# A change to a kernel

A Trainium2 kernel in raw Bass. Each change is traced through the code before it is run; then its result is given, and at the end why.

## The inputs

From the reference program:

~~~python
kernel_name = 'mk_macaron_d1_jaxref_r4_9d5a06'
~~~

The reference program's inputs, by name, type and shape:

~~~text
L0_attn_x: float32 [4, 1024, 256]
L0_attn_lnq_s: float32 [256]
L0_attn_lnq_b: float32 [256]
L0_attn_Wq: float32 [256, 1024]
L0_attn_bq: float32 [1024]
L0_attn_lnk_s: float32 [256]
L0_attn_lnk_b: float32 [256]
L0_attn_Wk: float32 [256, 1024]
L0_attn_bk: float32 [1024]
L0_attn_lnv_s: float32 [256]
L0_attn_lnv_b: float32 [256]
L0_attn_Wv: float32 [256, 1024]
L0_attn_bv: float32 [1024]
L0_attn_Wo: float32 [1024, 256]
L0_attn_bo: float32 [256]
L0_attn_lnm_s: float32 [256]
L0_attn_lnm_b: float32 [256]
L0_attn_W1: float32 [256, 512]
L0_attn_b1: float32 [512]
L0_attn_W2: float32 [512, 256]
L0_attn_b2: float32 [256]
L0_ffn_gate_W: float32 [256, 8]
L0_ffn_W1: float32 [8, 256, 128]
L0_ffn_b1: float32 [8, 128]
L0_ffn_W2: float32 [8, 128, 256]
L0_ffn_b2: float32 [8, 256]
L0_ffn_Ws1: float32 [256, 128]
L0_ffn_bs1: float32 [128]
L0_ffn_Ws2: float32 [128, 256]
L0_ffn_bs2: float32 [256]
L0_ffn_route_scale: float32 []
~~~

## The kernel

This version passes the check below. Parts that the changes do not touch are left out, as marked.

~~~python
from contextlib import ExitStack
import numpy as np
import concourse.bass as bass
from concourse import mybir
F32 = mybir.dt.float32
F32R = mybir.dt.float32r
U32 = mybir.dt.uint32
ALU = mybir.AluOpType
ACT = mybir.ActivationFunctionType
AX = mybir.AxisListType
P = 128
B, S, D = 4, 1024, 256
# ... lines 13 to 19 left out
BT = 512
NT = BT // P
NB = TOK // BT
# ... lines 23 to 48 left out
        self.first = Room(57, 48)
# ... lines 50 to 75 left out
def ffn_phase(nc, turns, tag, src, dst, w, tail):
# ... lines 77 to 87 left out
    if tail:
# ... lines 89 to 100 left out
        kept.update(ident=ident, b2s=b2s, mhalf=mhalf, b1=b1, gwp=gwp, rsc=rsc, iota=iota, ebase=ebase, bias=bias,
                    w1=w1_kept, w2=w2_kept, sel=sel_kept, small=rooms.small.at, last=rooms.kept.at)
# ... lines 103 to 120 left out
        res = m.sb("res", [P, NT, D], room=rooms.tail)
        zz = m.sb("zz", [P, NT, D], room=rooms.tail)
        zn = m.sb("zn", [P, NT, D], room=rooms.tail)
# ... lines 124 to 131 left out
        zrs = m.sb("zrs", [P, NT], room=rooms.small)
        zshift = m.sb("zshift", [P, NT], room=rooms.small)
        HID_BANK, GBC_BANK, ACC_BANK, AUX_BANK = 0, 2, 4, 6
    else:
# ... lines 136 to 143 left out
        res = m.sb("res", [P, NT, D], room=rooms.wide)
# ... lines 145 to 175 left out
    names = ("veps x_in xres bn stats rstd xn xT_ps xT_hi xT_lo logits neg expneg "
             "gate gpad gT_ps gst hid gelu gbc gated h_hi h_lo out res res_out padded "
             "gf gates_out gates_in0 gates_in1")
    if tail:
        names += " gate_in w1_in w2_in gw_hi w_hi rounded gw_lo w_lo b2_stack kept"
        names += " z_veps z_bn z_stats z_rs z_rstd z zn zT_ps zT_hi zT_lo zT_out z_out qkv_in v_in sel_in scaled summed qs qkv_hi qkv_lo qkv_out bias_ps bias"
# ... lines 182 to 195 left out
    STEADY = dict(up_x=0, logits=1, neg=2, choices=3, gates=4, up_gates=6, gf=6, stack=6)
    FIRST = dict(stats=1, norm=2, up_x=3, logits=4, neg=5, choices=7, gates=7, up_gates=8, stack=8) if tail else \
        dict(stats=0, norm=1, up_x=2, logits=3, neg=4, choices=6, gates=7, up_gates=8, stack=8)
# ... lines 199 to 216 left out
    def on_sync(sp):
# ... lines 218 to 258 left out
        def store_rows(i, to):
            sp.wait_ge(s["res"], i * 2 + 2)
            sp.dma_start(to, res[:]).then_inc(s["res_out"], 16)
        def store_z(i, to):
            sp.wait_ge(s["z"], i + 1)
            sp.dma_start(to, zz[:]).then_inc(s["z_out"], 16)
# ... lines 265 to 276 left out
        def body(i, par):
# ... lines 278 to 289 left out
            if has(i, -1):
                sp.wait_ge(s["res"], i * 2)
            if has(i):
                sp.dma_start(xres[:], again).then_inc(s["xres"], 16)
            if has(i, -1):
                store_rows(i - 1, to)
            if has(i, 2):
                sp.wait_ge(s["xn"], i + 2)
                sp.dma_start(xin[:, par], ahead).then_inc(s["x_in"], 16)
            if tail and has(i, -1):
                store_z(i - 1, z_to)
            if has(i, 1) and not (isinstance(i, int) and i == 0):
                gates_across(i, counts)
        def store_qkv(k):
            sp.wait_ge(s["qkv_lo"], (k + 1) * DC)
            sp.dma_start(tail["w_split"][k], qkv_s[:].bitcast(F32)).then_inc(s["qkv_out"], 16)
        if tail:
            first_loads()
        else:
            whole.mlp["sync"](sp, dict(weights=weights_back, second=second_back, rows=rows_ahead))
        body(0, 0)
        if tail:
            store_qkv(0)
            store_qkv(1)
        body(1, 1)
        if tail:
            keep_weights()
        with sp.Fori(0, (NB - 4) // 2) as it:
            body(it * 2 + 2, 0)
            body(it * 2 + 3, 1)
        body(NB - 2, 0)
        if tail:
            store_qkv(2)
        body(NB - 1, 1)
        if not tail:
            store_rows(NB - 1, rows_of(dst, NB - 1))
            sp.wait_ge(s["res_out"], NB * 16 + 16)
            sp.wait_ge(s["w1_back"], 32)
            sp.wait_ge(s["w2_back"], 16)
        return dict(store_zT_ahead=lambda: store_zT(NB - 2, zT_rows(NB - 2)),
                    store_rows=lambda: store_rows(NB - 1, rows_of(dst, NB - 1)),
                    store_z=lambda: store_z(NB - 1, rows_of(tail["z"], NB - 1)),
                    store_zT=lambda: store_zT(NB - 1, zT_rows(NB - 1)))
    def on_scalar(act):
        def normalise(to, x, rstd, shift_, counted, tiles=range(NT)):
            for t in tiles:
# ... lines 336 to 345 stand in the diff
        def qkv_hi(k, c):
            if k == 0 and c == 0:
                act.wait_ge(s["qkv_in"], 64)
                act.wait_ge(s["qs"], 1)
            if k > 0 and c == 0:
                act.wait_ge(s["qkv_out"], k * 16)
            if k == 2 and c == 0:
                act.wait_ge(s["v_in"], 16)
            act.activation(qkv_s[:, c, 0], qkv_in[:, k, c], ACT.Identity, scale=ln[:, k, c, 0:1])\
                .then_inc(s["qkv_hi"], 1)
        def bias_product(k):
            act.wait_ge(s["qkv_lo"], (k + 1) * DC)
            act.activation(qkv_in[:, k, 1], qkv_in[:, k, 1], ACT.Identity, scale=ln[:, k, 1, 1:2]).then_inc(s["scaled"], 1)
        def xt_hi(i, par, ps=aux):
            for c in range(DC):
                act.wait_ge(s["xT_ps"], i * DC + c + 1)
                act.activation(xT[:, par, c, 0], ps[:, c], ACT.Identity).then_inc(s["xT_hi"], 1)
        def gate_copy(i):
            act.wait_ge(s["gT_ps"], i + 1)
            if not on_pe(i - 1):
                act.wait_ge(s["gates_out"], (i - 2) * 16)
            act.activation(gf[EXACT:EXACT + E], up_bank(i - 1)[EXACT:EXACT + E, 0], ACT.Identity).then_inc(s["gf"], 1)
        def zt_hi(i, c, ps):
            act.wait_ge(s["zT_ps"], i * DC + c + 1)
            if c == 0:
                act.wait_ge(s["zT_out"], i * 16 + 16)
            act.activation(zT[:, c, 0], ps, ACT.Identity).then_inc(s["zT_hi"], 1)
        def hi(i, e, first):
            if e >= 3 or not first:
                act.wait_ge(s["out"], i * NE + e - 2)
            if shared(e):
                act.wait_ge(s["gelu"], i * NE + e + 1)
                from_ = act_out
            else:
                act.wait_ge(s["gated"], i * E + e)
                from_ = gated
            act.activation(hp[:, e % 3, 0], from_[:, e % 3], ACT.Identity).then_inc(s["h_hi"], 1)
        def body(i, par, first, last):
            for e in range(NE):
                act.wait_ge(s["hid"], i * NE + e + 1)
                if e >= 3 or not first:
                    act.wait_ge(s["h_lo"], i * NE + e - 2)
                act.activation(act_out[:, e % 3], hid[:, (par + e) % 2], ACT.Gelu,
                               bias=b1[:, weights_of(e):weights_of(e) + 1]).then_inc(s["gelu"], 1)
                if tail or first:
                    if e > 0:
                        hi(i, e - 1, first)
                    elif not first:
                        hi(i - 1, E, False)
                else:
                    if e == 0 and isinstance(i, int) and i == 1:
                        hi(0, E, False)
                    hi(i, e, first)
                if now("up_x", e, first) and not last:
                    xt_hi(i + 1, 1 - par, up_bank(i))
                if now("gf", e, first) and not last:
                    gate_copy(i + 1)
                if e == 4 and tail and not first:
                    z_norm(i - 1)
                if e == 7 and tail and not first:
                    zn_norm(i - 1)
                if e == 8 and tail and not first:
                    for c in range(DC):
                        zt_hi(i - 1, c, aux[:, c])
                if tail and (first or last):
                    for k, c in QKV_AT.get((first, e), ()):
                        qkv_hi(k, c)
                if tail and last and e in PRODUCTS_AT:
                    bias_product(PRODUCTS_AT[e])
        if tail:
            act.sem_inc(s["z_out"], 16)
            act.sem_inc(s["zT_out"], 16)
            act.preload_act_table(ACT.Exp)
            act.wait_ge(s["gate_in"], 64)
            act.activation(gwp[:, :, 0, :], gw_in[:].rearrange("p (c e) -> p c e", c=DC), ACT.Identity)\
                .then_inc(s["gw_hi"], 1)
            act.wait_ge(s["w1_in"], 32)
            act.activation(w1p[:, 0], w1_in[:], ACT.Identity).then_inc(s["w_hi"], 1)
            xt_hi(0, 0)
            act.wait_ge(s["sel_in"], 80)
            act.activation(b2s[:], b2_in[:], ACT.Identity).then_inc(s["rounded"], 1)
            act.activation(sel[:], sel_in[:], ACT.Identity).then_inc(s["rounded"], 1)
            act.wait_ge(s["w2_in"], 16)
            act.activation(w2p[:, 0], w2_in[:], ACT.Identity).then_inc(s["w_hi"], 1)
            act.wait_ge(s["neg"], 1)
            act.activation(nl[:], nl[:], ACT.Exp).then_inc(s["expneg"], 1)
            act.preload_act_table(ACT.Gelu)
        else:
            whole.mlp["scalar"](act, dict(xt_hi=lambda: xt_hi(0, 0)))
            act.preload_act_table(ACT.Gelu)
# ... lines 436 to 442 stand in the diff
            pool.memset(b2_in[:], 0.0)
            pool.memset(mhalf[:], -0.5)
            pool.memset(ebase[:], E_NUM)
        def pad():
            pool.memset(gpad[:], 0.0).then_inc(s["padded"], 1)
            pool.wait_ge(s["padded"], 1)
            pool.memset(gpad[:, :, 2 * E:LOW + E + 1:LOW - E], 1.0).then_inc(s["padded"], 1)
            pool.wait_ge(s["padded"], 2)
        def rstds(stats, ready, rstd, veps, powed, n, minus_mean=None):
            pool.wait_ge(ready, n)
            stand_alone(pool, turns)
            if minus_mean is not None:
                pool.tensor_scalar(minus_mean[:], stats[:, :, 0], -1.0, 0.0, ALU.mult, ALU.add)
            pool.tensor_scalar(rstd[:], stats[:, :, 1], EPS, None, ALU.add).then_inc(veps, 1)
            pool.wait_ge(veps, n)
            pool.tensor_tensor(rstd[:], rstd[:], mhalf[:], ALU.pow).then_inc(powed, 1)
        def x_rstd(i):
            rstds(mv, s["stats"], rs, s["veps"], s["rstd"], i + 1)
        def z_rstds(i, which):
            n = i * 2 + which + 1
            rstds(zmv, s["z_stats"], zrs, s["z_veps"], s["z_rs"], n, zshift)
            pool.wait_ge(s["z_rs"], n)
            pool.tensor_tensor(zshift[:], zshift[:], zrs[:], ALU.mult).then_inc(s["z_rstd"], 1)
        def expneg(i):
            pool.wait_ge(s["neg"], i + 1)
            pool.tensor_tensor(nl[:].rearrange("p t e -> p (t e)"), ebase[:],
                               nl[:].rearrange("p t e -> p (t e)"), ALU.pow).then_inc(s["expneg"], 1)
        def body(i, par, first, last):
            if first:
                x_rstd(1)
            if not last:
                expneg(i + 1)
            if tail and not first:
                z_rstds(i - 1, 0)
                z_rstds(i - 1, 1)
            if has(i, 2):
                x_rstd(i + 2)
        if tail:
            first_fills()
            pad()
            x_rstd(0)
        else:
            whole.mlp["gpsimd"](pool, dict(pad=pad, x_rstd=lambda: x_rstd(0), expneg=lambda: expneg(0)))
        over_blocks(pool, body)
        return dict(z_rstds=lambda which: z_rstds(NB - 1, which))
    def on_vector(dve):
        def norm_stats(x, t6, out, bn, stats, nbn, tiles=range(NT)):
            for t in tiles:
                o = dve.bn_stats(t6[:, t], x[:, t])
            if tiles[-1] < NT - 1:
# ... lines 493 to 587 left out
        def result(i):
# ... lines 589 to 591 left out
            for h in range(2):
                t = slice(2 * h, 2 * h + 2)
                dve.scalar_tensor_tensor(out=res[:, t], in0=acc[:, t], scalar=0.5,
                                         in1=xres[:, t], op0=ALU.mult, op1=ALU.add).then_inc(s["res"], 1)
        def z_stats(i):
            dve.wait_ge(s["res"], i * 2 + 2)
            norm_stats(res, zst6, zmv, s["z_bn"], s["z_stats"], i * 2 + 1)
        def zz_stats(i, tiles=range(NT)):
            dve.wait_ge(s["z"], i + 1)
            norm_stats(zz, zst6, zmv, s["z_bn"], s["z_stats"], i * 2 + 2, tiles)
# ... lines 602 to 614 left out
        def zt_lo(i, c, ps):
# ... lines 616 to 646 left out
        else:
# ... lines 648 to 651 left out
            whole.mlp["vector"](dve, dict(x_stats=lambda: x_stats(0, 0), x_norm=lambda: x_norm(0, 0, True),
                                          xt_lo=lambda: xt_lo(0, 0), neg_logits=lambda: neg_logits(0), gates=gates_ahead))
        def body(i, par, first, last):
            for e in range(NE):
# ... lines 656 to 686 left out
                if tail and not first:
                    if e == 2:
                        z_stats(i - 1)
                    if e == 5:
                        zz_stats(i - 1)
# ... lines 692 to 703 left out
                if tail and not first and e == 8:
                    for c in range(DC):
                        zt_lo(i - 1, c, aux[:, c])
# ... lines 707 to 721 left out
        return dict(z_stats=lambda: z_stats(NB - 1), zz_stats=lambda tiles: zz_stats(NB - 1, tiles),
                    bias=lambda ps: qkv_bias(ps, 2, LATER_BIAS),
                    zt_lo=lambda c, ps: zt_lo(NB - 1, c, ps))
    def on_tensor(pe):
# ... lines 726 to 773 left out
        def second_layer(i, e, par, first):
            if e == 0:
# ... lines 776 to 778 left out
                elif first:
                    pe.wait_ge(s["w2_back"], 16)
                    pe.wait_ge(whole.mlp["res"], NB)
                pe.wait_ge(s["gst"], i + 1)
                for t in range(NT):
                    if not first and t % 2 == 0:
                        pe.wait_ge(s["res"], i * 2 - 1 + t // 2)
# ... lines 786 to 821 left out
        def body(i, par, first, last):
            for e in range(NE):
# ... lines 824 to 851 left out
                if e == 8 and tail and not first:
# ... lines 853 to 856 left out
                    transposes(i - 1, zn, s["zn"], s["zT_ps"])
# ... lines 858 to 866 left out
        else:
            whole.mlp["tensor"](pe, dict(transposes=lambda: transposes(0, xn, s["xn"], s["xT_ps"]), logits=lambda: logits(0, 0)))
# ... lines 869 to 872 left out
        def zT_up(c, ps):
            if c == 0:
                pe.wait_ge(s["zn"], NB)
            for t in range(NT):
                o = pe.transpose(ps[:, t * P:(t + 1) * P], zn[:, t, c * P:(c + 1) * P], ident[:])
            o.then_inc(s["zT_ps"], 1)
        return dict(zT_up=zT_up, bias=later_bias)
    if tail:
        whole.ffn = dict(sync=on_sync, scalar=on_scalar, gpsimd=on_gpsimd, vector=on_vector, tensor=on_tensor)
# ... lines 882 to 897 left out
        @block.tensor
        def _(pe):
            on_tensor(pe)
def attention_phase(nc, turns, tag, w, zT, w_split, bias, att):
    PAIRS = AHD // P
    STEPS = 16
    ITER = 2 * STEPS
    NIT = B * PAIRS // 2
    LAG = 3
    QT = S // P
    NP = 4
    BLOCKS = 8
    whole = WHOLE[-1]
    kept = whole.kept
    f = whole.ffn_sems
    m = Bank(nc, whole.ctx, tag)
    rooms = Rooms()
    rooms.kept.at = kept["last"]
    ident, bsb = kept["ident"], kept["bias"]
    nmax = m.sb("nmax", [P, NP], room=rooms.kept)
    den = m.sb("den", [P, NP], room=rooms.kept)
    rden = m.sb("rden", [P, NP], room=rooms.kept)
    z_s = m.sb("z_s", [P, DC * 2, 2, BT], F32R, room=rooms.loads)
    wqk_s = m.sb("wqk_s", [P, 2, DC, 2, P], F32R, room=rooms.loads)
    wv_s = m.sb("wv_s", [P, DC, 2, 2 * P], F32R, room=rooms.xin)
    staged = m.sb("staged", [P, 2, BT], room=rooms.xin)
    v_s = m.sb("v_s", [P, 2, QT, 4, HD], F32R, room=rooms.second)
    v_b = m.sb("v_b", [P, QT, 4, HD], F32R, room=rooms.second)
    q_s = m.sb("q_s", [P, 2, 2, S], F32R, room=rooms.first)
    k_s = m.sb("k_s", [P, 2, 2, 2, S], F32R, room=rooms.first)
    pT = m.sb("pT", [P, 2, 2, QT, BT], F32R, room=rooms.wide)
    pr = m.sb("pr", [P, NP, S], room=rooms.rows)
    half = m.sb("half", [P, 2, BT], room=rooms.tail)
    ao = m.sb("ao", [P, 2, 2, BT], room=rooms.tail)
    pj = m.ps("pj", [P, BT], 0)
    ov = m.ps("ov", [P, BT], 1)
    tr = m.ps("tr", [P, 2, BT], 2)
    sc = m.ps("sc", [P, 2, S], 4)
    kept.update(last=rooms.kept.at, pj=pj)
    s = {n: m.sem(n) for n in (
        "z_in wqk_in wv_in v_in k_dup sc masked negmax exp rden normed tr tr_hi tr_lo "
        "pj staged head0_hi head1_hi v_hi first_split split pv half ov_read att att_out").split()}
    FIRST = [("K", 0), ("K", 1), ("Q", 0), ("Q", 1), ("V", 0), ("V", 1)]
    AT = {1: ("K", 0), 3: ("K", 1), 5: ("Q", 0), 9: ("Q", 1),
# ... lines 942 to 948 stand in the diff
    AHEAD = len(FIRST) + sum(x is not None for x in PLAN_FIRST) - PER
    PAIR_UP, QUERIES_UP = STEPS, STEPS + 10
    def plan(it):
        return PLAN_FIRST if isinstance(it, int) and it == 0 else PLAN
    def among(pieces, kind):
        return sum(x is not None and (x[0] == "V") == (kind == "V") for x in pieces)
    def before(it, k):
        ahead = len(FIRST) if isinstance(it, int) and it == 0 else it * PER + AHEAD
        return ahead + sum(x is not None for x in plan(it)[:k])
    def alike(it, k, kind):
        if isinstance(it, int) and it == 0:
            return among(FIRST, kind) + among(PLAN_FIRST[:k], kind)
        return it * (4 if kind == "V" else 8) + 4 + among(PLAN[:k], kind)
    def keys_up(it, slot):
        return 1 + next(k for k in range(slot * STEPS, ITER) if plan(it)[k] == ("K", 1))
    def ends(it):
        return isinstance(it, int) and it == NIT - 1
    def slot_of(it, k):
        n = len(FIRST) if isinstance(it, int) and it == 0 else AHEAD
        return (n + sum(x is not None for x in plan(it)[:k])) % 2
    def piece_at(it, k):
        return plan(it)[k] and not (ends(it) and k >= STEPS) and (*plan(it)[k], before(it, k), slot_of(it, k))
    def values_bank(v, last):
        return pj if last and v[2] == -1 else ov
    def over_iterations(eng, body):
        body(0, True, False)
        with eng.Fori(1, NIT - 1) as it:
            body(it, False, False)
        body(NIT - 1, False, False)
        body(NIT, False, True)
    def steps(last):
        return range(LAG + 5 if last else ITER)
    def transposes_at(k, first, last):
        return not (first and k < LAG) and not (last and k >= LAG)
    def values_at(k, first):
        j = k - LAG - 4
        if first and j < 0:
            return None
        block = j // 4
        return (block // 4) % 2, (block // 2) % 2, block, j % 4
    def finished_at(k, first):
        v = values_at(k - 1, first) if k > 0 or not first else None
        return v if v and v[3] == 3 else None
    def bank_of(n, start):
        return ov if start and n % 2 else pj
# ... lines 994 to 997 left out
    def on_sync(sp, ahead):
        rest = whole.ffn["sync"](sp)
# ... lines 1000 to 1044 left out
        rest["store_zT_ahead"]()
        rest["store_rows"]()
        sp.wait_ge(s["first_split"], 4)
        load_wqk(0, 1)
        rest["store_z"]()
# ... lines 1050 to 1052 left out
        def body(it, first, last):
# ... lines 1054 to 1064 left out
            if not ends(it):
# ... lines 1066 to 1068 left out
                if first:
                    rest["store_zT"]()
# ... lines 1071 to 1093 left out
        return slice(head * HD, head * HD + HD)
    def parts_of(kind, part, slot, pair_slot):
        cols = slice(part * BT, part * BT + BT)
        r0, r1 = rows_of_head(0), rows_of_head(1)
        if kind == "Q":
            hi = [q_s[r0, pair_slot, 0, cols], q_s[r1, pair_slot, 1, cols]]
            lo = [q_s[r1, pair_slot, 0, cols], q_s[r0, pair_slot, 1, cols]]
        else:
            hi = [k_s[r0, pair_slot, 0, 0, cols], k_s[r1, pair_slot, 1, 0, cols]]
            lo = [k_s[r0, pair_slot, 0, 1, cols], k_s[r1, pair_slot, 1, 1, cols]]
        return (staged[r0, slot], staged[r1, slot]), hi, lo
    def on_scalar(act, ahead):
        rest = whole.ffn["scalar"](act)
        act.preload_act_table(ACT.Exp)
        def bias_of(rows_, g, col):
            return bsb[rows_, g, col:col + 1] if isinstance(g, int) else bsb[rows_, bass.ds(g, 1), col]
        def stage(kind, n, slot, g, start):
            act.wait_ge(s["pj"], n + 1)
            if not start or n > 5:
                act.wait_ge(s["split"], n - 1)
            elif n >= 2:
                act.wait_ge(s["first_split"], n - 1)
            if kind == "V":
                o = act.activation(staged[:, slot], bank_of(n, start)[:], ACT.Identity)
            else:
                stand_alone(act, turns)
                o = act.activation(staged[:, slot], bank_of(n, start)[:], ACT.Identity,
                                   bias=bias_of(slice(0, P), g, "QK".index(kind)))
            o.then_inc(s["staged"], 1)
        def second_head_hi(kind, part, n):
            _, hi, _ = parts_of(kind, part, n % 2, 0)
            act.activation(hi[1], bank_of(n, True)[rows_of_head(1)], ACT.Identity, bias=bias_of(rows_of_head(1), 0, "QK".index(kind)))\
                .then_inc(s["head1_hi"], 1)
        for n, (kind, part) in enumerate(FIRST):
            stage(kind, n, n % 2, 0, True)
            if kind != "V":
                second_head_hi(kind, part, n)
        def body(it, first, last):
            for k in steps(last):
                tile = it * ITER + k - LAG
                v = finished_at(k, first)
                if v:
                    vslot, vhead, blk, _ = v
                    r = rows_of_head(vhead)
                    n = it * BLOCKS + blk
# ... lines 1139 to 1144 stand in the diff
                    g = (2 * it + blk // 4) % PAIRS
                    act.activation(ao[r, vslot, blk % 2], values_bank(v, last)[r], ACT.Identity,
                                   bias=bias_of(r, g, 2))\
                        .then_inc(s["ov_read"], 1)
                if transposes_at(k, first, last):
                    for part in range(2):
                        act.wait_ge(s["tr"], 2 * tile + part + 1)
                        u = (k - LAG) % ITER
                        act.activation(pT[:, (u // 4) % 2, 0, 4 * part:4 * part + 4, (u % 4) * P:(u % 4 + 1) * P],
                                       tr[:, part].rearrange("p (t q) -> p t q", t=4), ACT.Identity)\
                            .then_inc(s["tr_hi"], 1)
                if not last:
                    u = it * ITER + k
                    act.wait_ge(s["negmax"], u + 1)
                    act.activation(pr[:, k % NP], sc[:, k % 2], ACT.Exp, bias=nmax[:, k % NP:k % NP + 1],
                                   accum_out=den[:, k % NP:k % NP + 1]).then_inc(s["exp"], 1)
                    if piece_at(it, k):
                        kind, _, n, slot = piece_at(it, k)
                        if first and k == 4:
                            act.wait_ge(f["bias"], 4)
# ... lines 1165 to 1176 stand in the diff
        def v_parts(slot, t):
            to = (v_s[:, 0] if slot == 0 else v_b[:])[:, 2 * t:2 * t + 2]
            return to[:, :, 0::3], to[:, :, 1:3]
        def values_hi(part, n, slot, nv):
            from_ = staged[:, slot].rearrange("p (t s h f) -> p t s h f", t=2, s=2, h=2)
            pool.wait_ge(s["staged"], n + 1)
            stand_alone(pool, turns)
            for x in range(2):
                o = pool.tensor_scalar(v_parts(x, part)[0], from_[:, :, x], 1.0, 1.0, ALU.mult, ALU.mult)
            o.then_inc(s["v_hi"], 1)
        def values_lo(part, n, slot, nv):
            from_ = staged[:, slot].rearrange("p (t s h f) -> p t s h f", t=2, s=2, h=2)
            pool.wait_ge(s["v_hi"], nv + 1)
            stand_alone(pool, turns)
            for x in range(2):
                hi, lo = v_parts(x, part)
                o = pool.tensor_tensor(lo, from_[:, :, x], hi.bitcast(F32), ALU.subtract)
            o.then_inc(s["split"], 1)
        def heads_hi(kind, part, n, slot, pair_slot, nqk):
            (x0, x1), hi, _ = parts_of(kind, part, slot, pair_slot)
            pool.wait_ge(s["staged"], n + 1)
            stand_alone(pool, turns)
            pool.tensor_scalar(hi[0], x0, 1.0, 1.0, ALU.mult, ALU.mult).then_inc(s["head0_hi"], 1)
            pool.tensor_scalar(hi[1], x1, 1.0, 1.0, ALU.mult, ALU.mult).then_inc(s["head1_hi"], 1)
            pool.wait_ge(s["head1_hi"], nqk + 1)
        def heads_lo(kind, part, n, slot, pair_slot):
            (x0, x1), hi, lo = parts_of(kind, part, slot, pair_slot)
            pool.tensor_tensor(lo[0], x0, hi[0].bitcast(F32), ALU.subtract)
            pool.tensor_tensor(lo[1], x1, hi[1].bitcast(F32), ALU.subtract).then_inc(s["split"], 1)
            pool.wait_ge(s["split"], n + 1)
        for n, (kind, part) in enumerate(FIRST):
            if n == 4:
                pool.wait_ge(s["head0_hi"], 4)
                pool.wait_ge(s["first_split"], 4)
                pool.sem_inc(s["split"], 4)
            if kind == "V":
                values_hi(part, n, n % 2, n - 4)
                values_lo(part, n, n % 2, n - 4)
            else:
                (x0, _), hi, _ = parts_of(kind, part, n % 2, 0)
                pool.wait_ge(s["staged"], n + 1)
                pool.tensor_scalar(hi[0], x0, 1.0, 1.0, ALU.mult, ALU.mult).then_inc(s["head0_hi"], 1)
        def normalise(u, k):
            pool.wait_ge(s["rden"], u + 1)
            stand_alone(pool, turns)
            pool.tensor_scalar(pr[:, k % NP], pr[:, k % NP], rden[:, k % NP:k % NP + 1], 1.0,
                               ALU.mult, ALU.mult).then_inc(s["normed"], 1)
        def lows(it, k):
            if isinstance(it, int) and it >= NIT or not piece_at(it, k):
                return
            kind, part, n, slot = piece_at(it, k)
            if kind == "V":
                values_lo(part, n, slot, alike(it, k, "V"))
            else:
                pool.wait_ge(s["normed"], it * ITER + k + 1)
                heads_lo(kind, part, n, slot, (k // STEPS + 1) % 2)
        def body(it, first, last):
            for k in steps(last):
                if (k > 0 and not last) or (k == 0 and not first):
                    normalise(it * ITER + k - 1, (k - 1) % ITER)
                v = finished_at(k, first)
                if v and v[2] % 4 == 3:
                    pool.wait_ge(s["ov_read"], it * BLOCKS + v[2] + 1)
                    pool.wait_ge(s["half"], it * BLOCKS + v[2] + 1)
                    pool.tensor_tensor(ao[:, v[0]], ao[:, v[0]], half[:], ALU.add).then_inc(s["att"], 1)
                if k > 0 or not first:
                    lows(it, k - 1) if k > 0 else lows(it - 1, ITER - 1)
                if not last and piece_at(it, k):
                    kind, part, n, slot = piece_at(it, k)
                    if kind == "V":
                        values_hi(part, n, slot, alike(it, k, "V"))
# ... lines 1248 to 1255 stand in the diff
    def on_vector(dve, ahead):
        rest = whole.ffn["vector"](dve)
        for n, (kind, part) in enumerate(FIRST):
            if kind != "V":
                xs, hi, lo = parts_of(kind, part, n % 2, 0)
                for x in range(2):
                    dve.wait_ge(s["head%d_hi" % x], n + 1)
                    o = dve.tensor_tensor(lo[x], xs[x], hi[x].bitcast(F32), ALU.subtract)
                o.then_inc(s["first_split"], 1)
        def body(it, first, last):
            for k in steps(last):
                u = it * ITER + k
                v = finished_at(k, first)
                if v:
                    _, vhead, blk, _ = v
                    dve.wait_ge(s["pv"], it * BLOCKS + blk + 1)
                    if blk % 4 == 0 and not (first and blk < 4):
                        dve.wait_ge(s["att"], it * 2 + blk // 4)
                    if blk == 0 and first:
                        dve.wait_ge(f["res_out"], NB * 16 + 16)
                    dve.tensor_copy(half[rows_of_head(vhead), blk % 2], values_bank(v, last)[rows_of_head(1 - vhead)])\
                        .then_inc(s["half"], 1)
                if not last:
                    dve.wait_ge(s["sc"], u + 1)
                    if k % QT == 0:
                        dve.tensor_scalar(sc[0:1, k % 2, S - 1:S], sc[0:1, k % 2, S - 1:S], MASK, None,
                                          ALU.add).then_inc(s["masked"], 1)
                        dve.wait_ge(s["masked"], it * (ITER // QT) + k // QT + 1)
                    dve.tensor_reduce(nmax[:, k % NP:k % NP + 1], sc[:, k % 2], AX.X, ALU.max,
                                      negate=True).then_inc(s["negmax"], 1)
                if (k == 0 and not first) or (k > 0 and not last):
                    j = (k - 1) % NP
                    dve.wait_ge(s["exp"], u)
                    dve.reciprocal(rden[:, j:j + 1], den[:, j:j + 1]).then_inc(s["rden"], 1)
                if transposes_at(k, first, last):
                    t = (k - LAG) % ITER
                    for part in range(2):
                        dve.wait_ge(s["tr_hi"], 2 * (u - LAG) + part + 1)
                        to = pT[:, (t // 4) % 2, :, 4 * part:4 * part + 4, (t % 4) * P:(t % 4 + 1) * P]
                        dve.tensor_tensor(to[:, 1], tr[:, part].rearrange("p (t q) -> p t q", t=4),
                                          to[:, 0].bitcast(F32), ALU.subtract).then_inc(s["tr_lo"], 1)
                if ends(it) and k == STEPS + 6:
                    ahead["b1"]()
                if last and k in (2, 3):
# ... lines 1300 to 1311 stand in the diff
        PARTS = ((0, 0), (0, 1), (1, 0))
        def project(kind, part, n, start, halves=(0, 1)):
            bank = bank_of(n, start)
            if 0 in halves:
                if not start:
                    pe.wait_ge(s["staged"], n)
                elif n >= 2:
                    pe.wait_ge(s["staged"], n - 1)
                    pe.wait_ge(s["head1_hi"], n - 1)
            for h in halves:
                i = 0
                if kind in "QK":
                    for a, b in PARTS:
                        o = pe.matmul(bank[:], wqk_s[:, "QK".index(kind), h, a], z_s[:, h * 2 + b, part],
                                      start=(h == 0 and i == 0), stop=(h == 1 and i == 2), skip_group_check=True)
                        i += 1
                else:
                    col = ((2 * part + h) % NT) * P
                    for c in range(DC):
                        for a, b in PARTS:
                            o = pe.matmul(bank[:, h * 2 * P:(h + 1) * 2 * P],
                                          z_s[:, c * 2 + a, part // 2, col:col + P], wv_s[:, c, b],
                                          start=(i == 0), stop=(i == 5))
                            i += 1
            if 1 in halves:
                o.then_inc(s["pj"], 1)
        def halved(it, k):
            rows_late = isinstance(it, int) and it == 0 and k == STEPS + 1
            return 0 < k < ITER and not piece_at(it, k - 1) and not rows_late
        pe.wait_ge(s["wqk_in"], 32)
        pe.wait_ge(s["z_in"], 32)
        for n, (kind, part) in enumerate(FIRST):
            if n == 4:
                pe.wait_ge(s["wv_in"], 16)
            project(kind, part, n, True)
        def body(it, first, last):
            for k in steps(last):
                u = it * ITER + k
                slot, head, tile = k // STEPS, (k // QT) % 2, k % QT
                if not last:
                    if first and k == 0:
                        for t in range(12):
                            pe.transpose(tr[:, t % 2, 0:P], ident[:], ident[:])
                    if k % STEPS == 0:
                        pe.wait_ge(s["k_dup"], it * 64 + slot * 32 + 64)
# ... lines 1357 to 1360 left out
                        else:
                            pe.wait_ge(s["first_split"], 3)
                            pe.wait_ge(f["res"], NB * 2)
# ... lines 1364 to 1379 left out
                        for j in range(4):
                            o = pe.transpose(tr[:, part, j * P:(j + 1) * P],
                                             pr[:, (k - LAG) % NP, (4 * part + j) * P:(4 * part + j + 1) * P], ident[:])
                        o.then_inc(s["tr"], 1)
                v = values_at(k, first)
                if v and not (last and v[2] >= 0):
                    vslot, vhead, blk, q = v
                    if q == 0:
                        pe.wait_ge(s["tr_lo"], 2 * (u - LAG))
                        if blk == 0 and first:
                            pe.wait_ge(s["split"], before(it, 4))
                            pe.wait_ge(f["bias"], 4)
                        elif blk == 0:
                            pe.wait_ge(s["split"], before(it, 0))
                        if blk == 4:
                            pe.wait_ge(s["v_in"], it * 16 + 16)
                        if not (first and blk == 0) and not last:
                            pe.wait_ge(s["ov_read"], it * BLOCKS + blk)
                            pe.wait_ge(s["half"], it * BLOCKS + blk)
                    for kt in (2 * q, 2 * q + 1):
                        for a in range(2):
                            o = pe.matmul(values_bank(v, last)[:], v_s[:, vslot, kt, 2 * vhead:2 * vhead + 2]
                                          .rearrange("p k f -> p (k f)"), pT[:, blk % 2, a, kt],
                                          start=(kt == 0 and a == 0), stop=(kt == QT - 1 and a == 1))
                    if q == 3:
                        o.then_inc(s["pv"], 1)
                for j in (k, k + 1):
                    if last or j == ITER or not piece_at(it, j) or (j > k and not halved(it, j)):
                        continue
                    kind, part, n, _ = piece_at(it, j)
                    if kind == "K" and part == 0:
                        pe.wait_ge(s["wqk_in"], it * 64 + (j // STEPS) * 32 + 64)
                        if j >= STEPS:
                            pe.wait_ge(s["z_in"], it * 32 + 64)
                    if kind == "V" and part == 0:
                        pe.wait_ge(s["wv_in"], it * 16 + 32)
                    if first and j == STEPS + 1:
                        pe.wait_ge(f["zT_lo"], (NB + 1) * DC)
                    project(kind, part, n, False, (0,) if j > k else (1,) if halved(it, j) else (0, 1))
                if ends(it) and k == STEPS + 4:
                    ahead["b1"](pj)
                if first and k < 4:
                    if k == 0:
                        pe.wait_ge(s["staged"], 6)
# ... lines 1424 to 1434 stand in the diff
def mlp_phase(nc, turns, tag, w, att, z, x1, x2):
    PAIRS = AHD // P
    HP = PAIRS // 2
    HC = MH // P
    PARTS = ((0, 0), (0, 1), (1, 0))
    whole = WHOLE[-1]
    kept = whole.kept
    f, a = whole.ffn_sems, whole.att_sems
    m = Bank(nc, whole.ctx, tag)
    rooms = Rooms()
    rooms.kept.at = kept["last"]
    ident, mhalf = kept["ident"], kept["mhalf"]
    ln = m.sb("ln", [P, DC, 2], room=rooms.kept)
    b1_in = m.sb("b1_in", [P, HC], room=rooms.kept)
    b1 = m.sb("b1", [P, HC], room=rooms.kept)
    st6 = m.sb("st6", [P, NT, 6], room=rooms.kept)
    mv = m.sb("mv", [P, NT, 2], room=rooms.kept)
    rs = m.sb("rs", [P, NT], room=rooms.kept)
    shift = m.sb("shift", [P, NT], room=rooms.kept)
    wo_in = m.sb("wo_in", [P, PAIRS, D], room=rooms.loads)
    w1_in = m.sb("w1_in", [P, DC, MH], room=rooms.loads)
    w2_in = m.sb("w2_in", [P, HC, D], room=rooms.loads)
    rooms.loads.skip(2)
    bo = m.sb("bo", [P, D], room=rooms.loads)
    b2 = m.sb("b2", [P, D], room=rooms.loads)
    w1 = m.sb("w1", [P, 2, DC, MH], F32R, room=rooms.first)
    xin = m.sb("xin", [P, 2, NT, D], room=rooms.first)
    wo = m.sb("wo", [P, 2, PAIRS, D], F32R, room=rooms.first)
    att0_hi = m.sb("att0_hi", [P, PAIRS, BT], F32R, room=rooms.first)
    att0_lo = m.sb("att0_lo", [P, PAIRS, BT], F32R, room=rooms.rows)
    att1_hi = m.sb("att1_hi", [P, PAIRS, BT], F32R, room=rooms.wide)
    att1_lo = m.sb("att1_lo", [P, PAIRS, BT], F32R, room=rooms.wide)
    att_s = ((att0_hi, att0_lo), (att1_hi, att1_lo))
    hid_s = m.sb("hid_s", [P, HC, 2, BT], F32R, room=rooms.wide)
    act_out = m.sb("act_out", [P, HC, BT], room=rooms.wide)
    hT = m.sb("hT", [P, DC, 2, BT], F32R, room=rooms.wide)
    in0 = m.sb("in0", [P, HP, BT], room=rooms.xin)
    in1 = m.sb("in1", [P, HP, BT], room=rooms.second)
    att_in = (in0, in1)
    h = m.sb("h", [P, NT, D], room=rooms.second)
    hn = m.sb("hn", [P, NT, D], room=rooms.second)
    w2 = m.sb("w2", [P, 2, HC, D], F32R, room=rooms.second)
    res = m.sb("res", [P, NT, D], room=rooms.tail)
    rooms.tail.skip(8)
# ... lines 1479 to 1483 left out
    s = {n: m.sem(n) for n in (
        "w_in w_hi w_ready b1_ps att_in0 att_in1 att_hi att_lo z_in x_in zb x_b proj h bn stats "
        "veps rstd hn hT_ps hT_hi hT_lo hid gelu hid_hi hid_lo acc x_h res res_out").split()}
# ... lines 1487 to 1496 left out
    def on_sync(sp, ahead):
# ... lines 1498 to 1525 left out
        whole.att["sync"](sp, dict(loads=first_loads, values=second_loads, rows=row_loads))
# ... lines 1527 to 1531 left out
        def body(i, par):
# ... lines 1533 to 1548 left out
            if has(i, -1):
                sp.wait_ge(s["res"], i)
                sp.dma_start(to, res[:]).then_inc(s["res_out"], 16)
# ... lines 1552 to 1559 left out
    def on_scalar(act, ahead):
# ... lines 1561 to 1583 left out
        whole.att["scalar"](act, dict(att_hi=lambda half: att_hi(0, 0, half)))
# ... lines 1585 to 1613 left out
    def on_gpsimd(pool, ahead):
# ... lines 1615 to 1657 left out
        whole.att["gpsimd"](pool, dict(weights=weights))
# ... lines 1659 to 1682 left out
    def on_vector(dve, ahead):
# ... lines 1684 to 1697 left out
        def first_bias():
            dve.wait_ge(s["b1_ps"], 1)
            dve.tensor_tensor(b1[:], kept["pj"][:, 0:HC], b1_in[:], ALU.add)
        whole.att["vector"](dve, dict(b1=first_bias, att_lo=lambda half: att_lo(0, 0, half)))
# ... lines 1702 to 1704 left out
        def body(i, par):
# ... lines 1706 to 1740 left out
            if has(i, -1):
# ... lines 1742 to 1744 left out
                dve.tensor_tensor(res[:], acc[:], xin[:, 1 - par], ALU.add).then_inc(s["res"], 1)
# ... lines 1746 to 1748 left out
    def on_tensor(pe, ahead):
        def project(i, par, tiles):
            for t in tiles:
# ... lines 1752 to 1764 left out
        whole.att["tensor"](pe, dict(b1=first_bias))
# ... lines 1766 to 1773 left out
        def body(i, par):
# ... lines 1775 to 1778 left out
            if has(i, -1):
                if not has(i):
                    pe.wait_ge(s["res"], i - 1)
# ... lines 1782 to 1817 left out
    whole.mlp = dict(sync=on_sync, scalar=on_scalar, gpsimd=on_gpsimd, vector=on_vector, tensor=on_tensor, res=s["res"])
# ... lines 1819 to 1874 left out
~~~

## The check

Each version is built for the chip and then run in the instruction-level simulator with its race detector on. The run must end, and the outputs must be finite and agree with the reference within bounds. A version can fail by a data race, a semaphore race, a deadlock, NaN or inf, wrong values, a read of memory that it has not written, or a refusal by the build. The simulator fills memory that was never written with NaN and refuses most reads of bytes that still belong to an earlier tile. The race detector takes semaphore waits and drains, with what follows from them, as order. Queue order serves between TensorE's matmuls and transposes, except in the row-tile case below; on another engine it does not order a compute instruction's write after an earlier compute instruction's read, whatever the distance. It also counts as data races, when nothing orders them, two engines on one PSUM bank and 32-partition quadrant, reads included; two matmuls from different row tiles of one tiling mode into one bank and quadrant; and two Pool instructions in which different Q7 cores both read or both write the same 16 partitions, the cores being counted from each operand's start partition. A wait on an engine's compute instruction covers its earlier compute instructions. Most reads of SBUF or PSUM bytes last written under another tensor's name are refused, padding included.

## Change 1, to the kernel above

~~~diff
--- before.py
+++ after.py
@@ -336,10 +336,10 @@
                 o = act.activation(to[:, t], x[:, t], ACT.Identity, bias=shift_[:, t:t + 1], scale=rstd[:, t:t + 1])
             if tiles[-1] == NT - 1:
                 o.then_inc(counted, 1)
-        def z_norm(i):
+        def z_norm(i, tiles=range(NT)):
             act.wait_ge(s["z_rstd"], i * 2 + 1)
             act.wait_ge(s["z_out"], i * 16 + 16)
-            normalise(zz, res, zrs, zshift, s["z"])
+            normalise(zz, res, zrs, zshift, s["z"], tiles)
         def zn_norm(i, tiles=range(NT)):
             act.wait_ge(s["z_rstd"], i * 2 + 2)
             normalise(zn, zz, zrs, zshift, s["zn"], tiles)
@@ -436,7 +436,7 @@
         over_blocks(act, body)
         if tail:
             hi(NB - 1, E, False)
-        return dict(z_norm=lambda: z_norm(NB - 1), zn_norm=lambda tiles: zn_norm(NB - 1, tiles),
+        return dict(z_norm=lambda tiles: z_norm(NB - 1, tiles), zn_norm=lambda tiles: zn_norm(NB - 1, tiles),
                     zt_hi=lambda c, ps: zt_hi(NB - 1, c, ps))
     def on_gpsimd(pool):
         def first_fills():
@@ -942,7 +942,10 @@
           STEPS + 1: ("K", 0), STEPS + 3: ("K", 1), STEPS + 5: ("Q", 0), STEPS + 7: ("V", 0),
           STEPS + 9: ("Q", 1), STEPS + 11: ("V", 1), STEPS + 13: ("V", 2), STEPS + 15: ("V", 3)}
     AT_FIRST = {0: ("V", 2), 1: ("V", 3), 4: ("K", 0), 6: ("K", 1), 8: ("Q", 0), 10: ("Q", 1)}
-    ZT_UP = (13, 14)
+    Z_NORM = {3: range(0, 2), 5: range(2, 4)}
+    ZZ_STATS = {6: range(0, 2), 7: range(2, 4)}
+    ZN_NORM = {9: range(0, 2), 10: range(2, 4)}
+    ZT_UP = {12: 0, 14: 1}
     PLAN = [AT.get(k) for k in range(ITER)]
     PLAN_FIRST = [AT_FIRST.get(k) if k < STEPS else AT.get(k) for k in range(ITER)]
     PER = sum(x is not None for x in PLAN)
@@ -1139,6 +1142,7 @@
                     act.wait_ge(s["pv"], n + 1)
                     if blk == 0 and first:
                         act.wait_ge(f["z_out"], NB * 16 + 16)
+                        act.wait_ge(f["zn"], NB)
                     if blk % 4 == 0 and not first:
                         act.wait_ge(s["att_out"], it * 32 + (blk // 4) * 16 - 16)
                     stand_alone(act, turns)
@@ -1165,12 +1169,12 @@
                         stage(kind, n, slot, (2 * it + 1 + k // STEPS) % PAIRS, False)
                 if last and k in (2, 3):
                     ahead["att_hi"](k - 2)
-                if first and k == 2:
-                    rest["z_norm"]()
-                if first and k in (7, 9):
-                    rest["zn_norm"](range(k - 7, k - 5))
+                if first and k in Z_NORM:
+                    rest["z_norm"](Z_NORM[k])
+                if first and k in ZN_NORM:
+                    rest["zn_norm"](ZN_NORM[k])
                 if first and k in ZT_UP:
-                    rest["zt_hi"](k - ZT_UP[0], pj[:])
+                    rest["zt_hi"](ZT_UP[k], pj[:])
         over_iterations(act, body)
     def on_gpsimd(pool, ahead):
         rest = whole.ffn["gpsimd"](pool)
@@ -1248,8 +1252,8 @@
                     else:
                         pool.wait_ge(s["normed"], it * ITER + k)
                         heads_hi(kind, part, n, slot, (k // STEPS + 1) % 2, alike(it, k, kind))
-                if first and k in (1, 6):
-                    rest["z_rstds"](k // 6)
+                if first and k in (1, 7):
+                    rest["z_rstds"](k // 7)
                 if ends(it) and k >= STEPS:
                     ahead["weights"](k - STEPS)
         over_iterations(pool, body)
@@ -1300,12 +1304,12 @@
                     ahead["att_lo"](k - 2)
                 if first and k == 1:
                     rest["z_stats"]()
-                if first and k in (5, 6):
-                    rest["zz_stats"](range(2 * k - 10, 2 * k - 8))
+                if first and k in ZZ_STATS:
+                    rest["zz_stats"](ZZ_STATS[k])
                 if first and k == 3:
                     rest["bias"](ov)
-                if first and k in ZT_UP:
-                    rest["zt_lo"](k - ZT_UP[0], pj[:])
+                if first and k - 1 in ZT_UP:
+                    rest["zt_lo"](ZT_UP[k - 1], pj[:])
         over_iterations(dve, body)
     def on_tensor(pe, ahead):
         rest = whole.ffn["tensor"](pe)
@@ -1424,11 +1428,11 @@
                         pe.wait_ge(s["head1_hi"], 4)
                     rest["bias"](k, 4, ov)
                 if first and k in ZT_UP:
-                    if k == ZT_UP[0]:
+                    if ZT_UP[k] == 0:
                         pe.wait_ge(s["staged"], before(it, k))
                     else:
                         pe.wait_ge(f["zT_lo"], NB * DC + 1)
-                    rest["zT_up"](k - ZT_UP[0], pj[:])
+                    rest["zT_up"](ZT_UP[k], pj[:])
         over_iterations(pe, body)
     whole.att = dict(sync=on_sync, scalar=on_scalar, gpsimd=on_gpsimd, vector=on_vector, tensor=on_tensor)
     whole.att_sems = s
~~~

### Trace

1. The hunks in order.
   - `z_norm` gains `tiles`, passed to `normalise`. It touches `zz`, `res`, `zrs`, `zshift` and semaphore `z`.
   - The returned lambda takes `tiles`.
   - Tables `Z_NORM`, `ZZ_STATS`, `ZN_NORM` and `ZT_UP` appear; the last maps 12 to c=0 and 14 to c=1 (was 13, 14).
   - Scalar adds `act.wait_ge(f["zn"], NB)` before the first `ao` write.
   - Scalar z_norm moves from k=2 to k=3 and 5, zn_norm from 7 and 9 to 9 and 10, zt_hi from 13 and 14 to 12 and 14.
   - Pool's second `z_rstds` moves from k=6 to 7.
   - Vector zz_stats moves from 5 and 6 to 6 and 7, and zt_lo from 13 and 14 to 13 and 15.
   - Tensor zT_up moves from 13 and 14 to 12 and 14, in bank `pj`.

2. Does a split z_norm count `z` twice? `if tiles[-1] == NT - 1: o.then_inc(counted, 1)`. NT is 4. `range(0, 2)` ends at 1, so there is no increment; `range(2, 4)` ends at 3, giving one. `z` reaches NB once, at k=5. In-loop calls use the default and are unchanged. Closed.

3. Who may run before k=5 with half of `zz`? `zz_stats` waits `s["z"] >= i + 1`, NB here, at k=6. `store_z` waits the same. The increment is on the later ScalarE instruction and covers the k=3 ones. Both see all four tiles.

4. Chain for the statistics. Vector k=1 z_stats, Pool k=1 `z_rstds(0)` since 1 // 7 = 0, `z_rstd` = 2(NB-1)+1, Scalar k=3. Vector k=6 and 7, Pool k=7 with 7 // 7 = 1, `z_rstd` = 2NB, Scalar k=9 waiting i*2+2 = 2NB. The values agree.
   Pool rewrites `zrs` and `zshift` at k=7. Can Scalar k=5 still read them? Pool waits `z_stats`, whose last increment follows Vector's wait on `z`, raised by the last read. Ordered.
   Vector rewriting `zmv` follows Pool's first read through `z_rstd` and `z`.

5. Does Pool k=7 against Vector k=7 deadlock? Pool first does normalise(6), waiting `rden` 7, which Vector k=7 raises before its zz_stats. Vector k=7 needs sc 8, exp 7 and `tr_hi` for tile 4. Tile 4 needs normed 5, from Pool k=5. Nothing there needs the end of Pool k=7. Vector k=6 waits `z`, from Scalar k=5, which needs Pool k=1 and the already issued store of block NB-2. No cycle.

6. Sync now sits in `rest["store_z"]()` until Scalar k=5 rather than k=2. Is something it issues later needed at k 3 to 5? `load_wqk(0, 1)` precedes it, which serves the wait of 64 at j=4. The first `k_dup` 64 had to precede it already, since Tensor k=0 waits for it and the old z_norm followed exp at k=2. `k_dup` 96 is wanted at k=16, and `v_in` at blk 4. V pieces at k=0 and 1 have parts 2 and 3, with no load wait. Lines 1050 to 1064 are left out, but no printed wait in k=3..5 of the first iteration leads there.

7. Aliasing in `rooms.tail`. Of the old tiles, `res`, `zz` and `zn` are NT*D*4 = 4096 bytes each per partition. The new `half` is 2*512*4 = 4096 and `ao` 8192. So `half` lies on `res`, `ao` slot 0 on `zz`, slot 1 on `zn`. First `ao` write: `values_at` uses j = k-7, q=3 at k=10, so blk 0 finishes at k=11, into `ao[r, 0, 0]`, which is `zz` tiles 0 and 1.
   zn_norm now reads those at k=9, and tiles 2, 3 at k=10. ScalarE queue order alone would not count as order for a write after a read. The new wait `f["zn"] >= NB` comes before that write. `zn` gets its NB-th increment at k=10, on `range(2, 4)`, and its completion covers the k=9 reads. The same queue issued it earlier, so there is no self-wait cycle.
   Vector's reads of `zz` are covered through `z_stats`, Pool and `z_rstd`; the DMA read by the `z_out` wait, kept.

8. `half` over `res`: Vector writes at k=11. Scalar's reads of `res` end at k=5, and Vector waited `z` NB at k=6. Rows are stored: `res_out` is waited. Vector's own z_stats reads went through `z_stats`, Pool, Scalar and back by `z`. Closed.
   `ao` slot 1 starts with blk 4, at k=27. Tensor's reads of `zn` at k=12 and 14 precede its own `pv` 5. Closed.

9. Is bank `pj` free at k=12? First-half pieces stand at 0, 1, 4, 6, 8, 10. `before(0, 12)` = 6+6 = 12. The piece at k=10 is n=11, and its stage raises `staged` to 12, so Tensor's wait covers its read of `pj`. Half-projections with j=k+1 at k=11..15 would need a piece at 12..16; there is none. At k=16, j=17 is excluded by `rows_late`.

10. zT_up(0) waits `zn` NB, from Scalar k=10, while Tensor is at k=12. Scalar k=10 needs `sc` 11, tile 7's transposes and Pool k=7, all earlier. Scalar k=11 needs `pv` 1, from Tensor k=10. No cycle.
    Scalar k=12 zt_hi(0) waits `zT_ps`. Its `zT_out` comes from store_zT_ahead, ahead of store_z on Sync.

11. Tensor k=14 waits `zT_lo` NB*DC+1. Vector performs c=0 at k=13: `k - 1 in ZT_UP`, value 0. Old code also did c=0 at k=13, with the same threshold at Tensor k=14. The threshold's offset source is left out, but the producer count is unchanged. Vector k=13 needs Tensor k=13 and Scalar k=12 and 13 only, so it arrives.
    c=1: Tensor 14, Scalar 14, Vector 15. Vector k=15 needs `pv` 2, raised at Tensor k=14 before the zT_up, plus sc 16 and tile 12. None needs Tensor k=16. So if Sync issues `k_dup` 96 behind store_zT, it still moves.

12. The next user of `pj` is j=17, waiting `zT_lo` (NB+1)*DC, which now arrives from Vector k=15. That one wait covers Vector's read of the bank. Whether zt_lo waits zt_hi is in left-out lines the diff leaves alone; its subtraction needs the high part. Bank collisions are real by the Trainium skill's PSUM page, reads against reads included, so this order matters; the calls keep their hi-then-lo sequence.

13. Names: `zn` is in `names`, and Tensor waits on it for NB. The dict lookups are all guarded by `k in ...`. All lambdas taking `tiles` are called with one argument. No new tile or operand form.

14. Weighing: the riskiest new access is the k=9 and 10 reads of `zz` so close to the `ao` write at k=11; `act.wait_ge(f["zn"], NB)` closes it. The wait cycles traced all resolve to earlier steps. Residual doubt lies in Sync's left-out lines. The forecast is a pass.

Verdict before the run: it passes the check (chance of passing: 90 in 100).

### Result

The version passed the check. It also gave the right result on a Trainium2 chip.

## Why change 1 passed

A near version failed with a data race:

~~~text
RaceCondition: Single-core race (core 0)
WRITE(a_ao_117) without proper synchronization with prior op READ(f_zz_77) which is Activation instruction #295, but this WRITE is only synchronized with Activation instructions through #293.
Prior Instruction I-1518 : ACT Activation wait:S[f_z_rstd]>=16 out=[dt.float32@f_zn_78_set:[[1024, 128], [1, 256]]] in=[dt.float32@f_zz_77_set:[[1024, 128], [1, 256]], dt.float32@f_zshift_88_set:[[4, 128], [1, 1]], dt.float32@f_zrs_87_set:[[4, 128], [1, 1]], 0] func=ActivationFunctionType.Identity 
[cut]
~~~

From that version to this one:

~~~diff
--- before.py
+++ after.py
@@ -1143,4 +1143,5 @@
                     if blk == 0 and first:
                         act.wait_ge(f["z_out"], NB * 16 + 16)
+                        act.wait_ge(f["zn"], NB)
                     if blk % 4 == 0 and not first:
                         act.wait_ge(s["att_out"], it * 32 + (blk // 4) * 16 - 16)
~~~

The place that could most easily have broken is the first `ao` write, at k=11 of the first iteration. `zz` opens as `[P, NT, D]` and `ao` slot 0 takes its bytes, with `half` over `res`. Block 0 writes `ao[r, 0, 0]`, 2048 bytes per partition, over `zz` tiles 0 and 1.

The change moves the reads of those tiles from k=7 to k=9. `act.wait_ge(f["zn"], NB)` precedes the write. The increment that meets it comes from the `range(2, 4)` call at k=10, and a wait on an engine's compute instruction covers its earlier compute instructions, so the k=9 reads are covered.

The near version lacks exactly that line. Its message names `WRITE(a_ao_117)` against `READ(f_zz_77)`, Activation #295, with order known only through #293. The printed prior instruction writes `f_zn_78` and waits `f_z_rstd` >= 16, which is zn_norm at NB = 8. That it is one of the k=9 reads is likely; the message prints no tile index.

The rule is the check's own text: on an engine other than TensorE, queue order does not order a compute instruction's write after an earlier compute instruction's read. In the kernel before the change the k=7 reads were likely covered by later waits on ScalarE's work. Its k=9 reads were of tiles 2 and 3, which this write does not touch.

The trace in hindsight. The forecast was right. Step 7 decided it: it placed `ao` slot 0 on `zz`, found the first write at k=11 and named the new wait as the closing line. The near version's run confirms that pair of buffers.

Step 13 is false in "The dict lookups are all guarded by `k in ...`": the one for zt_lo is guarded by `k - 1 in ZT_UP`, which still protects `ZT_UP[k - 1]`.

Steps 6, 10 and 11 leaned on Sync lines left out, and step 12 on the unprinted waits of zt_lo. The pass settles the doubts about a deadlock and a bank conflict for the simulator; the chip run shows only that its result was right.

To carry over. When reads of an old tile move later on ScalarE, find the first write to a new tile on the same bytes and check for a wait that covers the last of those reads, even when reader and writer share the queue.
